# A change to a kernel

A Trainium2 kernel in raw Bass. Each change is traced through the code before it is run; then its result is given, and at the end why.

## The inputs

The reference program's inputs, by name, type and shape:

~~~text
r_x: int32 [2048, 24]
L0_rec_emb: float32 [24001, 32]
L0_rec_se_w1: float32 [3, 24]
L0_rec_se_w2: float32 [24, 3]
L0_rec_bl_W: float32 [276, 32, 32]
L0_rec_bl_b: float32 [276, 32]
L0_rec_w1: float32 [17664, 64]
L0_rec_b1: float32 [64]
L0_rec_g1: float32 [64]
L0_rec_be1: float32 [64]
L0_rec_w2: float32 [64, 32]
L0_rec_b2: float32 [32]
L0_rec_g2: float32 [32]
L0_rec_be2: float32 [32]
L0_rec_w3: float32 [32, 1]
L0_rec_b3: float32 [1]
~~~

## The kernel

This version passes the check below.

~~~python
from contextlib import ExitStack
import concourse.bass as bass
from concourse import mybir
F32 = mybir.dt.float32
F32R = mybir.dt.float32r
I32 = mybir.dt.int32
ALU = mybir.AluOpType
ACT = mybir.ActivationFunctionType
PARTS = 128
FIELDS_PER_BLOCK = 4
CB = 512
BN_EPS = 1e-5
EV_BLOCKS = 10
NAT_BLOCKS = 4
STACK_SLOTS = 7
Q_SLOTS = 5
Y_SLOTS = 3
W_PIECES = 4
MLP_PIECES = 4
ROWS_AT = (14, 40, 58)
HIDDEN_AT = 62
HIDDEN_APART = 2
GATES_AT = (67, 68, 69)
FIRST_SPLIT_AT = 71
SPLIT_AT = {6: 1, 18: 2, 30: 3, 42: 4, 57: 5}
HIGH_LEAD = 5
def plan_groups(F):
    nb = F // FIELDS_PER_BLOCK
    first = [i * F - i * (i + 1) // 2 for i in range(F)]
    def pair(i, j):
        return first[i] + j - i - 1
    groups, placed, tiles = [], [], 0
    def full_groups(i):
        nonlocal tiles
        for J in range(i // 4 + 1, nb):
            for q in range(4):
                placed.append((pair(i, 4 * J + q), tiles, q, len(groups)))
            groups.append((J, [(i, tiles)], True))
            tiles += 1
    for I in range(nb):
        i0, i1, i2, i3 = range(4 * I, 4 * I + 4)
        full_groups(i0)
        full_groups(i1)
        if I == nb - 2:
            full_groups(i2)
            full_groups(i3)
        x_group = (I, [(i0, tiles), (i1, tiles + 1)], False)
        y_group = (I, [(i1, tiles + 2), (i2, tiles + 3)], False)
        first_tile, tiles = tiles, tiles + 4
        if I < nb - 2:
            x_at = len(groups)
            groups.append(x_group)
            full_groups(i2)
            y_at = len(groups)
            groups.append(y_group)
            full_groups(i3)
        elif I == nb - 2:
            x_at, y_at = len(groups), len(groups) + 1
            groups += [x_group, y_group]
        else:
            y_at, x_at = len(groups), len(groups) + 1
            groups += [y_group, x_group]
        for q, j in ((1, i1), (2, i2), (3, i3)):
            placed.append((pair(i0, j), first_tile, q, x_at))
        placed.append((pair(i1, i3), first_tile + 1, 0, x_at))
        placed.append((pair(i1, i2), first_tile + 2, 2, y_at))
        placed.append((pair(i2, i3), first_tile + 3, 3, y_at))
    return groups, placed, tiles
def lay_out(F, E, bl_W, bl_b, w1, se_w1, se_w2, b1, g1, be1, w2, b2, g2, be2, w3, b3):
    import numpy as np
    groups, placed, tiles = plan_groups(F)
    M1, M2 = w1.shape[1], w3.shape[0]
    R = se_w1.shape[0]
    pair_weights = np.zeros((E, 4 * tiles, E), bl_W.dtype)
    mlp_weights = np.zeros((4, E, len(groups), 2, M1), w1.dtype)
    biases = np.zeros((4, E, len(groups)), bl_b.dtype)
    w1_of_pair = w1.reshape(2, -1, E, M1)
    for p, tile, q, g in placed:
        pair_weights[:, 4 * tile + q, :] = bl_W[p]
        mlp_weights[q, :, g, :, :] = w1_of_pair[:, p].transpose(1, 0, 2)
        biases[q, :, g] = bl_b[p]
    pair_weights = pair_weights.reshape(E, W_PIECES, -1).transpose(1, 0, 2)
    down = np.repeat(se_w1.T.reshape(-1, 4, R).transpose(1, 0, 2), E, axis=0)
    up = np.zeros((4, E, F * E), se_w2.dtype)
    up[:, 0:R, :] = np.repeat(se_w2.T, E, axis=1)
    vectors1 = np.tile(np.stack([b1, g1, be1], axis=1), (2, 1))
    second = np.zeros((2, M1, 2, M2), w2.dtype)
    third = np.zeros((4, M2, 4), w3.dtype)
    for half in range(2):
        second[half, :, half, :] = w2
    for n in range(4):
        third[n, :, n] = w3[:, 0]
    vectors2 = np.tile(np.stack([b2, g2, be2, np.full_like(b2, b3[0])], axis=1), (2, 1))
    return {"pair_weights": pair_weights.reshape(PARTS, -1), "mlp_weights": mlp_weights.reshape(PARTS, -1),
            "biases": biases.reshape(PARTS, -1), "down": down.reshape(PARTS, -1), "up": up.reshape(PARTS, -1),
            "vectors1": vectors1, "vectors2": vectors2,
            "second": second.reshape(PARTS, -1), "third": third.reshape(PARTS, -1)}
def build(nc, x, emb, pair_weights, mlp_weights, biases, down, up, vectors1, vectors2, second, third, out):
    B, F = x.shape
    rows, E = emb.shape
    vocab = (rows - 1) // F
    M1, M2 = second.shape[0] // 2, second.shape[1] // 2
    NB = F // FIELDS_PER_BLOCK
    R = down.shape[1] // NB
    NCH = B // CB
    TB = CB // PARTS
    assert E * FIELDS_PER_BLOCK == PARTS and M1 == 64 and M2 == 32 and B == 4 * CB
    groups, _, NT = plan_groups(F)
    NG = len(groups)
    NPAIR = NB // 2
    users = sorted({i for _, parts, _ in groups for i, _ in parts})
    NU = len(users)
    first_of_field = {i: min(g for g, (_, parts, _) in enumerate(groups) if i in [a for a, _ in parts]) for i in users}
    last_of_field = {i: max(g for g, (_, parts, _) in enumerate(groups) if i in [a for a, _ in parts]) for i in users}
    last_full_of_block = {J: max([g for g, (b, _, f) in enumerate(groups) if b == J and f], default=None)
                          for J in range(NB)}
    last_of_block = {J: max(g for g, (b, _, _) in enumerate(groups) if b == J) for J in range(NB)}
    plain_steps = [("group", g) for g in range(NG)]
    full_steps = []
    for g in range(NG):
        full_steps += [("rows", k) for k in range(NPAIR) if ROWS_AT[k] == g]
        full_steps += [("gates", k) for k in range(NPAIR) if GATES_AT[k] == g]
        full_steps.append(("group", g))
    assert len(full_steps) % Y_SLOTS == 0 and NG % Y_SLOTS == 0
    steps = [(n, kind, k) for n in range(NCH) for kind, k in (full_steps if n < NCH - 1 else plain_steps)]
    def field_at(i, n):
        at = n * NU + users.index(i)
        return at, at % STACK_SLOTS
    def stack_landed(i, n):
        at, _ = field_at(i, n)
        return (at // STACK_SLOTS + 1) * 64
    def field_before(i, n):
        at, _ = field_at(i, n)
        return None if at < STACK_SLOTS else (users[(at - STACK_SLOTS) % NU], (at - STACK_SLOTS) // NU)
    def ev_slot(J, n):
        return (n * NB + J) % EV_BLOCKS
    def block_before(J, n):
        m = n * NB + J - EV_BLOCKS
        return None if m < 0 else (m % NB, m // NB)
    with ExitStack() as ctx:
        def sb(name, shape, dt=F32):
            return ctx.enter_context(nc.sbuf_tensor(name, shape, dt))
        def ps(name, shape, dt=F32):
            return ctx.enter_context(nc.psum_tensor(name, shape, dt))
        def sem(name):
            return ctx.enter_context(nc.semaphore(name))
        pairW = sb("pairW", [PARTS, NT * PARTS], F32R)
        mlpW = sb("mlpW", [PARTS, NG, 2, M1])
        pair_bias = sb("pair_bias", [PARTS, NG])
        gate_down = sb("gate_down", [PARTS, NB, R])
        gate_up = sb("gate_up", [PARTS, F * E], F32R)
        ident = sb("ident", [PARTS, PARTS])
        w2s = sb("w2s", [PARTS, 2 * M2])
        w3s = sb("w3s", [PARTS, 4])
        vec1 = sb("vec1", [PARTS, 3])
        vec2 = sb("vec2", [2 * M2, 4])
        b3s = vec2[0:4, 3:4]
        EV = sb("EV", [PARTS, EV_BLOCKS, 2, CB])
        Q = sb("Q", [PARTS, Q_SLOTS, 2, CB])
        HL = sb("HL", [PARTS, 2, 2, 2, CB], F32R)
        stack = sb("stack", [PARTS, STACK_SLOTS, 2, CB], F32R)
        nat = sb("nat", [PARTS, NAT_BLOCKS, TB, PARTS])
        a_stack = sb("a_stack", [PARTS, CB], F32R)
        H = sb("H", [PARTS, 2, CB])
        xs = sb("xs", [PARTS, B // PARTS, F], I32)
        field_base = sb("field_base", [PARTS, F], I32)
        stats1 = sb("stats1", [PARTS, 4 * 6])
        stats2 = sb("stats2", [2 * M2, NCH * 6])
        bn = sb("bn", [PARTS, 2, 8])
        WP = NT * PARTS // W_PIECES
        w_low = EV[:, 6:9, :, :].rearrange("p j s b -> p (j s b)")[:, 0:WP]
        w_high = Q[:].rearrange("p k s b -> p (k s b)")[:, 0:WP].bitcast(F32R)
        up_raw = EV[:, 9, :, :].rearrange("p s b -> p (s b)")[:, 0:F * E]
        act1 = HL[:, 0, 0, :, :].bitcast(F32)
        act2 = HL[:, 0, 1, 0, :].bitcast(F32)
        lin2 = HL[0:2 * M2, 1, 0, :, :].bitcast(F32)
        probs = HL[0:4, 1, 1, 0, :].bitcast(F32)
        Y = [ps(f"Y{k}", [PARTS, 2, CB]) for k in range(Y_SLOTS)]
        sums = [ps(f"sums{k}", [PARTS, CB]) for k in range(2)]
        def acc(n):
            return sums[n % 2]
        def hidden_even(n):
            return sums[n % 2][0:R, :]
        def hidden_odd(n):
            return sums[n % 2][PARTS // 2:PARTS // 2 + R, :]
        def z_of(n):
            return EV[0:R, ev_slot(0, n), 1, :]
        def half_sums(n):
            return EV[0:M1, ev_slot(NB - 1, n), 1, :]
        def h_of(n):
            return H[(n % 2) * M1:(n % 2 + 1) * M1, n // 2, :]
        x_in, base_done, idx_done = sem("x_in"), sem("base_done"), sem("idx_done")
        ident_clear, ident_done, a_clear = sem("ident_clear"), sem("ident_done"), sem("a_clear")
        up_in, hi_up, up_ready = sem("up_in"), sem("hi_up"), sem("up_ready")
        w_in, hi_w, lo_w, pairW_in = sem("w_in"), sem("hi_w"), sem("lo_w"), [sem(f"pairW_in{c}") for c in range(W_PIECES)]
        down_in, bias_in, vectors_in = sem("down_in"), sem("bias_in"), sem("vectors_in")
        mlpW_in = [sem(f"mlpW_in{c}") for c in range(MLP_PIECES)]
        gathered = [sem(f"gathered{k}") for k in range(NAT_BLOCKS)]
        t_done, en_ready, vn_ready = sem("t_done"), sem("en_ready"), sem("vn_ready")
        z_done, z_even, z_summed = sem("z_done"), sem("z_even"), sem("z_summed")
        a_high, a_ready, a_split, b_done = sem("a_high"), sem("a_ready"), sem("a_split"), sem("b_done")
        hi_ready, lo_ready = sem("hi_ready"), sem("lo_ready")
        stack_in = [sem(f"stack_in{s}") for s in range(STACK_SLOTS)]
        swapped = [sem(f"swapped{J}") for J in range(NB)]
        y_done, q_done, q_free = sem("y_done"), sem("q_done"), sem("q_free")
        halves_moved, h_ready, stats_taken = sem("halves_moved"), sem("h_ready"), sem("stats_taken")
        stat1, sd1, norm1, act1_done = sem("stat1"), sem("sd1"), sem("norm1"), sem("act1_done")
        lin2_done, lin2_ready = sem("lin2_done"), sem("lin2_ready")
        stat2, sd2, norm2, act2_done = sem("stat2"), sem("sd2"), sem("norm2"), sem("act2_done")
        out_lin, prob_done, stored = sem("out_lin"), sem("prob_done"), sem("stored")
        GATHERS = 16 * FIELDS_PER_BLOCK * TB
        def gathered_through(J, n):
            return ((n * NB + J) // NAT_BLOCKS + 1) * GATHERS
        def nat_slot(J, n):
            return (n * NB + J) % NAT_BLOCKS
        mlp_groups = [range(c * NG // MLP_PIECES, (c + 1) * NG // MLP_PIECES) for c in range(MLP_PIECES)]
        block = ctx.enter_context(nc.Block())
        @block.sync
        def _(sp):
            sp.dma_start(xs[:], x.rearrange("(t p) f -> p t f", p=PARTS)).then_inc(x_in, 16)
            sp.dma_start(w_low, pair_weights).then_inc(w_in, 16)
            sp.dma_start(up_raw, up).then_inc(up_in, 16)
            sp.dma_start(gate_down[:].rearrange("p j r -> p (j r)"), down).then_inc(down_in, 16)
            sp.dma_start(pair_bias[:], biases).then_inc(bias_in, 16)
            def spread_weights(c):
                cols = slice(c * WP, (c + 1) * WP)
                sp.wait_ge(hi_w, 1)
                for q in (0, 1):
                    sp.dma_start(pairW[q * E:(q + 1) * E, cols].bitcast(F32),
                                 w_high[c * E:(c + 1) * E, :].bitcast(F32)).then_inc(pairW_in[c], 16)
                sp.wait_ge(lo_w, 1)
                for q in (2, 3):
                    sp.dma_start(pairW[q * E:(q + 1) * E, cols].bitcast(F32),
                                 w_low[c * E:(c + 1) * E, :]).then_inc(pairW_in[c], 16)
            def load_mlp(c):
                part = slice(mlp_groups[c].start, mlp_groups[c].stop)
                sp.dma_start(mlpW[:, part, :, :].rearrange("p g a m -> p (g a m)"),
                             mlp_weights[:, part.start * 2 * M1:part.stop * 2 * M1]).then_inc(mlpW_in[c], 16)
            for c in range(W_PIECES):
                spread_weights(c)
                load_mlp(c)
            sp.dma_start(vec1[:], vectors1).then_inc(vectors_in, 16)
            sp.dma_start(vec2[:], vectors2).then_inc(vectors_in, 16)
            sp.dma_start(w2s[:], second).then_inc(vectors_in, 16)
            sp.dma_start(w3s[:], third).then_inc(vectors_in, 16)
            def build_stack(i, n):
                I, r = i // 4, i % 4
                at, slot = field_at(i, n)
                sp.wait_ge(lo_ready, n * NB + I + 1)
                if at >= STACK_SLOTS:
                    before, its_chunk = field_before(i, n)
                    sp.wait_ge(y_done, its_chunk * NG + last_of_field[before] + 1)
                for q in range(4):
                    sp.dma_start(stack[q * E:(q + 1) * E, slot, :, :].bitcast(F32),
                                 HL[r * E:(r + 1) * E, I % 2, :, q % 2, :].bitcast(F32)).then_inc(stack_in[slot], 16)
            def swap(J, n):
                sp.wait_ge(lo_ready, n * NB + J + 1)
                if last_full_of_block[J] is not None:
                    sp.wait_ge(q_done, n * NG + last_full_of_block[J] + 1)
                where = ev_slot(J, n)
                sp.dma_start(EV[0:E, where, :, :], EV[3 * E:4 * E, where, :, :]).then_inc(swapped[J], 16)
            low_at = {J: g for g, J in SPLIT_AT.items()}
            for n in range(NCH):
                for i in users[0:4]:
                    build_stack(i, n)
                swap(0, n)
                for g in range(NG):
                    for i in users[4:]:
                        freed = last_of_field[users[users.index(i) - STACK_SLOTS]] + 1 if users.index(i) >= STACK_SLOTS else 0
                        if g == max(low_at[i // 4], freed):
                            build_stack(i, n)
                    for J in range(1, NB):
                        if g == max(low_at[J], last_full_of_block[J] + 1):
                            swap(J, n)
            sp.wait_ge(prob_done, 1)
            sp.dma_start(out.rearrange("(n b) -> n b", b=CB), probs).then_inc(stored, 16)
            sp.wait_ge(stored, 16)
        @block.gpsimd
        def _(pool):
            nc.gpsimd.iota(field_base[:], pattern=[[vocab, F]], base=0, channel_multiplier=0
                           ).then_inc(base_done, 1)
            pool.wait_ge(ident_clear, 1)
            nc.gpsimd.affine_select(out=ident[:], in_=ident[:], compare_op=ALU.not_equal, fill=1.0, base=0,
                                    pattern=[[-1, PARTS]], channel_multiplier=1).then_inc(ident_done, 1)
            pool.wait_ge(base_done, 1)
            pool.wait_ge(x_in, 16)
            nc.gpsimd.tensor_tensor(xs[:], xs[:], field_base[:].unsqueeze(1).to_broadcast([PARTS, B // PARTS, F]),
                                    ALU.add).then_inc(idx_done, 1)
            pool.wait_ge(idx_done, 1)
            for n in range(NCH):
                for J in range(NB):
                    m = n * NB + J - NAT_BLOCKS
                    if m >= 0:
                        pool.wait_ge(t_done, m // 2 + 1)
                    for t in range(TB):
                        for r in range(FIELDS_PER_BLOCK):
                            f = FIELDS_PER_BLOCK * J + r
                            nc.gpsimd.indirect_dma_start(
                                nat[:, nat_slot(J, n), t, r * E:(r + 1) * E], None, emb,
                                bass.IndirectOffsetOnAxis(ap=xs[:, n * TB + t, f:f + 1], axis=0)
                            ).then_inc(gathered[nat_slot(J, n)], 16)
        @block.tensor
        def _(pe):
            def fill_rows(k, slot, n):
                for J in (2 * k, 2 * k + 1):
                    pe.wait_ge(gathered[nat_slot(J, n)], gathered_through(J, n))
                    for t in range(TB):
                        mm = nc.tensor.transpose(Y[slot][:, J % 2, t * PARTS:(t + 1) * PARTS],
                                                 nat[:, nat_slot(J, n), t, :], ident[:])
                mm.then_inc(t_done, 1)
            def gate_hidden(k, n):
                pe.wait_ge(en_ready, n * NPAIR + k + 1)
                if k == 0 and n >= 2:
                    pe.wait_ge(h_ready, n - 1)
                for J, to in ((2 * k, hidden_even(n)), (2 * k + 1, hidden_odd(n))):
                    mm = nc.tensor.matmul(to, gate_down[:, J, :], EV[:, ev_slot(J, n), 0, :],
                                          start=(k == 0), stop=(k == NPAIR - 1))
                if k == NPAIR - 1:
                    mm.then_inc(z_done, 1)
            def fill_gates(k, slot, n):
                if k == 0:
                    pe.wait_ge(a_split, 2 * n + 2)
                for J in (2 * k, 2 * k + 1):
                    mm = nc.tensor.matmul(Y[slot][:, J % 2, :], gate_up[:, J * PARTS:(J + 1) * PARTS], a_stack[:],
                                          start=True, stop=True)
                mm.then_inc(b_done, 1)
            def fill_products(g, slot, n):
                _, parts, _ = groups[g]
                for i, tile in parts:
                    if g == first_of_field[i]:
                        pe.wait_ge(stack_in[field_at(i, n)[1]], stack_landed(i, n))
                    if n == 0:
                        pe.wait_ge(pairW_in[tile * PARTS // WP], 64)
                for s in range(2):
                    for k, (i, tile) in enumerate(parts):
                        mm = nc.tensor.matmul(Y[slot][:, s, :], pairW[:, tile * PARTS:(tile + 1) * PARTS],
                                              stack[:, field_at(i, n)[1], s, :],
                                              start=(k == 0), stop=(k == len(parts) - 1))
                mm.then_inc(y_done, 1)
            def contract(g, n):
                if n == 0 and g in [part.start for part in mlp_groups]:
                    pe.wait_ge(mlpW_in[[part.start for part in mlp_groups].index(g)], 16)
                if g == 0:
                    pe.wait_ge(z_summed, n + 1)
                pe.wait_ge(q_done, n * NG + g + 1)
                where = (n * NG + g) % Q_SLOTS
                for s in range(2):
                    mm = nc.tensor.matmul(acc(n)[s * M1:(s + 1) * M1, :], mlpW[:, g, s, :], Q[:, where, s, :],
                                          start=(g == 0), stop=(g == NG - 1))
                mm.then_inc(q_free, 1)
            def fill(step, slot):
                n, kind, k = step
                if kind == "group":
                    fill_products(k, slot, n)
                elif kind == "rows":
                    fill_rows(k, slot, n + 1)
                else:
                    fill_gates(k, slot, n + 1)
            def wait_taken(step):
                n, kind, k = step
                if kind == "group":
                    pe.wait_ge(q_done, n * NG + k + 1)
                elif kind == "rows":
                    pe.wait_ge(en_ready, (n + 1) * NPAIR + k + 1)
                else:
                    pe.wait_ge(vn_ready, (n + 1) * NPAIR + k + 1)
            pe.wait_ge(ident_done, 1)
            pe.wait_ge(down_in, 16)
            for k in range(NPAIR):
                fill_rows(k, k, 0)
                if k:
                    gate_hidden(k - 1, 0)
            gate_hidden(NPAIR - 1, 0)
            pe.wait_ge(up_ready, 2)
            for k in range(NPAIR):
                fill_gates(k, k, 0)
            for k in range(Y_SLOTS):
                pe.wait_ge(vn_ready, k + 1)
                fill(steps[k], k)
            for c in range(0, len(steps), Y_SLOTS):
                for slot in range(Y_SLOTS):
                    if c + Y_SLOTS + slot < len(steps):
                        wait_taken(steps[c + slot])
                        fill(steps[c + Y_SLOTS + slot], slot)
                for n, kind, k in steps[c:c + Y_SLOTS]:
                    if kind == "group":
                        contract(k, n)
                    elif kind == "rows":
                        gate_hidden(k, n + 1)
            pe.wait_ge(vectors_in, 16 * 4)
            for k in range(2):
                pe.wait_ge(act1_done, k + 1)
                nc.tensor.matmul(Y[k][0:2 * M2, 0, :], w2s[:], act1[:, k, :],
                                 start=True, stop=True).then_inc(lin2_done, 1)
            pe.wait_ge(act2_done, 2)
            nc.tensor.matmul(Y[2][0:4, 0, :], w3s[:], act2, start=True, stop=True).then_inc(out_lin, 1)
        @block.scalar
        def _(act):
            act.wait_ge(w_in, 16)
            nc.scalar.copy(w_high, w_low).then_inc(hi_w, 1)
            act.wait_ge(up_in, 16)
            nc.scalar.copy(gate_up[:], up_raw).then_inc(hi_up, 1)
            def take_rows(k, slot, n):
                act.wait_ge(t_done, n * NPAIR + k + 1)
                for J in (2 * k, 2 * k + 1):
                    if n == 1 and J < 4:
                        for c in range(W_PIECES):
                            act.wait_ge(pairW_in[c], 64)
                        act.wait_ge(up_ready, 2)
                    if block_before(J, n) is not None:
                        old, its_chunk = block_before(J, n)
                        act.wait_ge(q_done, its_chunk * NG + last_of_block[old] + 1)
                        if old == NB - 1:
                            act.wait_ge(h_ready, its_chunk + 1)
                first = ev_slot(2 * k, n)
                nc.scalar.copy(EV[:, first:first + 2, 0, :], Y[slot][:]).then_inc(en_ready, 1)
            def hidden(n):
                act.wait_ge(z_done, n + 1)
                if n == 0:
                    act.wait_ge(a_clear, 1)
                else:
                    act.wait_ge(b_done, n * NPAIR)
                nc.scalar.copy(z_of(n), hidden_even(n)).then_inc(z_even, 1)
                act.wait_ge(z_summed, n + 1)
                for q in range(2):
                    part = nc.scalar.activation(a_stack[q * E:q * E + R, :], z_of(n), ACT.Relu, scale=1.0 / E)
                part.then_inc(a_high, 1)
                act.wait_ge(a_high, n + 1)
                nc.scalar.activation(z_of(n), z_of(n), ACT.Relu, scale=1.0 / E).then_inc(a_ready, 1)
            def high(J, n):
                if J == 0:
                    act.wait_ge(vn_ready, n * NPAIR + 1)
                else:
                    act.wait_ge(vn_ready, n * NPAIR + J // 2 + 1)
                m = n * NB + J - 2
                if m >= 0:
                    for i in users:
                        if i // 4 == m % NB:
                            act.wait_ge(stack_in[field_at(i, m // NB)[1]], stack_landed(i, m // NB))
                nc.scalar.copy(HL[:, J % 2, :, 0, :], EV[:, ev_slot(J, n), :, :]).then_inc(hi_ready, 1)
            def move_halves(n):
                act.wait_ge(q_free, (n + 1) * NG)
                nc.scalar.activation(half_sums(n), acc(n)[M1:2 * M1, :], ACT.Identity, bias=vec1[M1:2 * M1, 0:1]
                                     ).then_inc(halves_moved, 1)
            for k in range(NPAIR):
                take_rows(k, k, 0)
            hidden(0)
            high(0, 0)
            act.wait_ge(vectors_in, 16 * 4)
            for c, (n, kind, k) in enumerate(steps):
                if kind == "rows":
                    take_rows(k, c % Y_SLOTS, n + 1)
                elif kind == "group":
                    for g, J in SPLIT_AT.items():
                        if k == max(0, g - HIGH_LEAD):
                            high(J, n)
                    if n < NCH - 1 and k == HIDDEN_AT:
                        hidden(n + 1)
                    if n < NCH - 1 and k == FIRST_SPLIT_AT:
                        high(0, n + 1)
                    if n and k == 0:
                        move_halves(n - 1)
            move_halves(NCH - 1)
            def take_root(layer, stat, sd, width):
                act.wait_ge(stat, 2)
                nc.scalar.activation(bn[0:width, layer, 3:4], bn[0:width, layer, 2:3], ACT.Sqrt).then_inc(sd, 1)
            take_root(0, stat1, sd1, PARTS)
            act.wait_ge(norm1, 4)
            for k in range(2):
                nc.scalar.activation(act1[:, k, :], H[:, k, :], ACT.Relu,
                                     scale=bn[:, 0, 5:6], bias=bn[:, 0, 7:8]).then_inc(act1_done, 1)
            for k in range(2):
                act.wait_ge(lin2_done, k + 1)
                nc.scalar.activation(lin2[:, k, :], Y[k][0:2 * M2, 0, :], ACT.Identity, bias=vec2[:, 0:1]
                                     ).then_inc(lin2_ready, 1)
            take_root(1, stat2, sd2, 2 * M2)
            act.wait_ge(norm2, 4)
            for k in range(2):
                nc.scalar.activation(act2[k * 2 * M2:(k + 1) * 2 * M2, :], lin2[:, k, :], ACT.Relu,
                                     scale=bn[0:2 * M2, 1, 5:6], bias=bn[0:2 * M2, 1, 7:8]).then_inc(act2_done, 1)
            act.wait_ge(out_lin, 1)
            nc.scalar.activation(probs, Y[2][0:4, 0, :], ACT.Sigmoid, bias=b3s).then_inc(prob_done, 1)
        @block.vector
        def _(dve):
            nc.vector.memset(ident[:], 0.0).then_inc(ident_clear, 1)
            nc.vector.memset(a_stack[:].bitcast(F32), 0.0).then_inc(a_clear, 1)
            dve.wait_ge(hi_w, 1)
            nc.vector.tensor_tensor(w_low.bitcast(F32R), w_low, w_high.bitcast(F32), ALU.subtract).then_inc(lo_w, 1)
            dve.wait_ge(hi_up, 1)
            for q in (1, 3):
                part = gate_up[q * E:(q + 1) * E, :]
                nc.vector.tensor_tensor(part, up_raw[q * E:(q + 1) * E, :], part.bitcast(F32), ALU.subtract
                                        ).then_inc(up_ready, 1)
            def sum_hidden(n):
                dve.wait_ge(z_even, n + 1)
                nc.vector.tensor_tensor(z_of(n), hidden_odd(n), z_of(n), ALU.add).then_inc(z_summed, 1)
            def split_hidden(n):
                dve.wait_ge(a_ready, n + 1)
                for q in (2, 3):
                    nc.vector.tensor_tensor(a_stack[q * E:q * E + R, :], z_of(n),
                                            a_stack[0:R, :].bitcast(F32), ALU.subtract).then_inc(a_split, 1)
            def gate_blocks(k, slot, n):
                dve.wait_ge(b_done, n * NPAIR + k + 1)
                first = ev_slot(2 * k, n)
                nc.vector.scalar_tensor_tensor(out=EV[:, first:first + 2, 1, :], in0=Y[slot][:], scalar=0.0,
                                               in1=EV[:, first:first + 2, 0, :], op0=ALU.max, op1=ALU.mult
                                               ).then_inc(vn_ready, 1)
            def low(J, n):
                dve.wait_ge(hi_ready, n * NB + J + 1)
                nc.vector.tensor_tensor(HL[:, J % 2, :, 1, :], EV[:, ev_slot(J, n), :, :],
                                        HL[:, J % 2, :, 0, :].bitcast(F32), ALU.subtract).then_inc(lo_ready, 1)
            def multiply(g, slot, n):
                J, parts, full = groups[g]
                is_y = not full and parts[0][0] % FIELDS_PER_BLOCK == 1
                if full:
                    dve.wait_ge(vn_ready, n * NPAIR + J // 2 + 1)
                elif not is_y:
                    dve.wait_ge(swapped[J], (n + 1) * 16)
                dve.wait_ge(y_done, n * NG + g + 1)
                at = n * NG + g
                if at >= Q_SLOTS:
                    dve.wait_ge(q_free, at - Q_SLOTS + 1)
                else:
                    for c in range(W_PIECES):
                        dve.wait_ge(pairW_in[c], 64)
                part = slice(2 * E if is_y else 0, PARTS)
                nc.vector.scalar_tensor_tensor(out=Q[part, at % Q_SLOTS, :, :], in0=Y[slot][part],
                                               scalar=pair_bias[part, g:g + 1],
                                               in1=EV[part, ev_slot(J, n), :, :], op0=ALU.add, op1=ALU.mult
                                               ).then_inc(q_done, 1)
            def add_halves(n):
                dve.wait_ge(halves_moved, n + 1)
                nc.vector.tensor_tensor(h_of(n), acc(n)[0:M1, :], half_sums(n), ALU.add).then_inc(h_ready, 1)
            def chunk_stats(n):
                dve.wait_ge(h_ready, n + 1)
                half = slice((n % 2) * M1, (n % 2 + 1) * M1)
                nc.vector.bn_stats(stats1[half, (n // 2) * 6:(n // 2 + 1) * 6], h_of(n)).then_inc(stats_taken, 1)
            sum_hidden(0)
            split_hidden(0)
            for k in range(NPAIR):
                gate_blocks(k, k, 0)
            low(0, 0)
            dve.wait_ge(bias_in, 16)
            for c, (n, kind, k) in enumerate(steps):
                if kind == "gates":
                    gate_blocks(k, c % Y_SLOTS, n + 1)
                elif kind == "group":
                    if k in SPLIT_AT:
                        low(SPLIT_AT[k], n)
                    if n < NCH - 1 and k == HIDDEN_AT:
                        sum_hidden(n + 1)
                    if n < NCH - 1 and k == HIDDEN_AT + HIDDEN_APART:
                        split_hidden(n + 1)
                    if n and k == Y_SLOTS:
                        add_halves(n - 1)
                        chunk_stats(n - 1)
                    multiply(k, c % Y_SLOTS, n)
                    if n < NCH - 1 and k == FIRST_SPLIT_AT:
                        low(0, n + 1)
            add_halves(NCH - 1)
            chunk_stats(NCH - 1)
            dve.wait_ge(vectors_in, 16 * 4)
            for layer, (stat, sd, norm, stats, vec, width) in enumerate((
                    (stat1, sd1, norm1, stats1, vec1, PARTS), (stat2, sd2, norm2, stats2, vec2, 2 * M2))):
                half = width // 2
                if layer == 1:
                    for k in range(2):
                        dve.wait_ge(lin2_ready, k + 1)
                        nc.vector.bn_stats(stats[:, k * 6:(k + 1) * 6], lin2[:, k, :]).then_inc(stats_taken, 1)
                before = (0, NCH + 2)[layer]
                dve.wait_ge(stats_taken, (NCH, NCH + 4)[layer])
                for k in range(2):
                    nc.vector.tensor_copy(stats[k * half:(k + 1) * half, 12:24],
                                          stats[(1 - k) * half:(2 - k) * half, 0:12]).then_inc(stats_taken, 1)
                dve.wait_ge(stats_taken, (NCH + 2, NCH + 6)[layer])
                col = [bn[0:width, layer, k:k + 1] for k in range(8)]
                nc.vector.bn_aggr(bn[0:width, layer, 0:2], stats[:]).then_inc(stat, 1)
                dve.wait_ge(stat, 1)
                nc.vector.tensor_scalar(col[2], col[1], BN_EPS, None, ALU.add).then_inc(stat, 1)
                dve.wait_ge(sd, 1)
                nc.vector.reciprocal(col[4], col[3]).then_inc(norm, 1)
                dve.wait_ge(norm, 1)
                nc.vector.tensor_tensor(col[5], col[4], vec[0:width, 1:2], ALU.mult).then_inc(norm, 1)
                dve.wait_ge(norm, 2)
                nc.vector.tensor_tensor(col[6], col[5], col[0], ALU.mult).then_inc(norm, 1)
                dve.wait_ge(norm, 3)
                nc.vector.tensor_tensor(col[7], vec[0:width, 2:3], col[6], ALU.subtract).then_inc(norm, 1)
_PLACED = ["pair_weights", "mlp_weights", "biases", "down", "up", "vectors1", "vectors2", "second", "third"]
def kernel(**inputs):
    import numpy as np
    import concourse.bacc as bacc
    from concourse.bass_utils import run_bass_kernel_spmd
    nc = bacc.Bacc("TRN2", target_bir_lowering=False, num_devices=1)
    given = {name.removeprefix("L0_rec_"): np.asarray(a) for name, a in inputs.items()}
    F, E = given["r_x"].shape[1], given["emb"].shape[1]
    placed = lay_out(F, E, *[given[n] for n in ("bl_W", "bl_b", "w1", "se_w1", "se_w2", "b1", "g1", "be1",
                                                "w2", "b2", "g2", "be2", "w3", "b3")])
    arrays, args = {}, []
    for name, a in [("x", given["r_x"]), ("emb", given["emb"])] + [(n, placed[n]) for n in _PLACED]:
        a = np.ascontiguousarray(a)
        arrays[f"in_{name}"] = a
        args.append(nc.dram_tensor(f"in_{name}", a.shape, mybir.dt.from_np(a.dtype), kind="ExternalInput").ap())
    out = nc.dram_tensor("out_prob", (arrays["in_x"].shape[0],), F32, kind="ExternalOutput").ap()
    build(nc, *args, out)
    r = run_bass_kernel_spmd(nc, [arrays], core_ids=[0])
    return r.results[0]["out_prob"]
~~~

## The check

Each version is built for the chip and then run in the instruction-level simulator with its race detector on. The run must end, and the outputs must be finite and agree with the reference within bounds. A version can fail by a data race, a semaphore race, a deadlock, NaN or inf, wrong values, a read of memory that it has not written, or a refusal by the build. The simulator fills memory that was never written with NaN and refuses most reads of bytes that still belong to an earlier tile.

## Change 1, to the kernel above

~~~diff
--- before.py
+++ after.py
@@ -4,6 +4,8 @@
 F32 = mybir.dt.float32
 F32R = mybir.dt.float32r
 I32 = mybir.dt.int32
+F16 = mybir.dt.float16
+BF16 = mybir.dt.bfloat16
 ALU = mybir.AluOpType
 ACT = mybir.ActivationFunctionType
 PARTS = 128
@@ -17,11 +19,16 @@
 Y_SLOTS = 3
 W_PIECES = 4
 MLP_PIECES = 4
-ROWS_AT = (14, 40, 58)
-HIDDEN_AT = 62
+PICK = 8
+TABLE_SLOTS = 3
+PART_SLOTS = 2
+HOT_SLOTS = 4
+SPREAD_SLOTS = 2
+ROWS_AT = ((8, 24, 54), (8, 30, 56), (14, 40, 58))
+HIDDEN_AT = (58, 60, 62)
 HIDDEN_APART = 2
-GATES_AT = (67, 68, 69)
-FIRST_SPLIT_AT = 71
+GATES_AT = ((63, 64, 65), (65, 66, 67), (67, 68, 69))
+FIRST_SPLIT_AT = (68, 69, 71)
 SPLIT_AT = {6: 1, 18: 2, 30: 3, 42: 4, 57: 5}
 HIGH_LEAD = 5
 def plan_groups(F):
@@ -116,13 +123,16 @@
                           for J in range(NB)}
     last_of_block = {J: max(g for g, (b, _, _) in enumerate(groups) if b == J) for J in range(NB)}
     plain_steps = [("group", g) for g in range(NG)]
-    full_steps = []
-    for g in range(NG):
-        full_steps += [("rows", k) for k in range(NPAIR) if ROWS_AT[k] == g]
-        full_steps += [("gates", k) for k in range(NPAIR) if GATES_AT[k] == g]
-        full_steps.append(("group", g))
-    assert len(full_steps) % Y_SLOTS == 0 and NG % Y_SLOTS == 0
-    steps = [(n, kind, k) for n in range(NCH) for kind, k in (full_steps if n < NCH - 1 else plain_steps)]
+    def full_steps(n):
+        found = []
+        for g in range(NG):
+            found += [("rows", k) for k in range(NPAIR) if ROWS_AT[n][k] == g]
+            found += [("gates", k) for k in range(NPAIR) if GATES_AT[n][k] == g]
+            found.append(("group", g))
+        assert len(found) % Y_SLOTS == 0
+        return found
+    assert NG % Y_SLOTS == 0
+    steps = [(n, kind, k) for n in range(NCH) for kind, k in (full_steps(n) if n < NCH - 1 else plain_steps)]
     def field_at(i, n):
         at = n * NU + users.index(i)
         return at, at % STACK_SLOTS
@@ -164,6 +174,7 @@
         H = sb("H", [PARTS, 2, CB])
         xs = sb("xs", [PARTS, B // PARTS, F], I32)
         field_base = sb("field_base", [PARTS, F], I32)
+        row_numbers = sb("row_numbers", [PARTS, PICK], I32)
         stats1 = sb("stats1", [PARTS, 4 * 6])
         stats2 = sb("stats2", [2 * M2, NCH * 6])
         bn = sb("bn", [PARTS, 2, 8])
@@ -171,6 +182,25 @@
         w_low = EV[:, 6:9, :, :].rearrange("p j s b -> p (j s b)")[:, 0:WP]
         w_high = Q[:].rearrange("p k s b -> p (k s b)")[:, 0:WP].bitcast(F32R)
         up_raw = EV[:, 9, :, :].rearrange("p s b -> p (s b)")[:, 0:F * E]
+        VP = vocab // PICK
+        TABLE = FIELDS_PER_BLOCK * PICK * E
+        HOT = FIELDS_PER_BLOCK * CB
+        spare_mlp = mlpW[:].rearrange("p g a m -> p (g a m)")[0:VP, NG // MLP_PIECES * 2 * M1:]
+        spare_hl = HL[:].rearrange("p j s k b -> p (j s k b)")
+        spare_q = Q[:].rearrange("p k s b -> p (k s b)")[0:VP, WP:]
+        tables = [spare_mlp[:, k * TABLE:(k + 1) * TABLE] for k in range(TABLE_SLOTS)]
+        rests = [spare_mlp[:, (TABLE_SLOTS + k) * TABLE:(TABLE_SLOTS + k + 1) * TABLE] for k in range(PART_SLOTS)]
+        lows_at = (TABLE_SLOTS + PART_SLOTS) * TABLE
+        lows = [spare_mlp[:, lows_at + k * TABLE // 2:lows_at + (k + 1) * TABLE // 2].bitcast(BF16)
+                for k in range(PART_SLOTS)]
+        hots = [spare_hl[0:VP, k * HOT // 2:(k + 1) * HOT // 2].bitcast(BF16) for k in range(HOT_SLOTS)]
+        spread_x = [spare_q[:, k * HOT // 2:(k + 1) * HOT // 2].bitcast(F16) for k in range(SPREAD_SLOTS)]
+        x_float = H[:, 0, 0:TB * F]
+        x_turned = H[0:F, 1, 0:CB // 2].bitcast(F16)
+        field_pick = H[0:F, 0, TB * F:TB * F + F // 2].bitcast(F16)
+        row_names = H[0:VP, 0, TB * F + F:TB * F + F + PICK]
+        def upper(words):
+            return words.bitcast(BF16).rearrange("p (n two) -> p n two", two=2)[:, :, 1]
         act1 = HL[:, 0, 0, :, :].bitcast(F32)
         act2 = HL[:, 0, 1, 0, :].bitcast(F32)
         lin2 = HL[0:2 * M2, 1, 0, :, :].bitcast(F32)
@@ -190,6 +220,12 @@
         def h_of(n):
             return H[(n % 2) * M1:(n % 2 + 1) * M1, n // 2, :]
         x_in, base_done, idx_done = sem("x_in"), sem("base_done"), sem("idx_done")
+        names_done, names_ready, x_floated, pick_ready = sem("names_done"), sem("names_ready"), sem("x_floated"), sem("pick_ready")
+        x_rows_done, x_turned_ready = sem("x_rows_done"), sem("x_turned_ready")
+        table_in = [sem(f"table_in{k}") for k in range(TABLE_SLOTS)]
+        rest_done, parts_ready = sem("rest_done"), sem("parts_ready")
+        spread_done, spread_ready = sem("spread_done"), sem("spread_ready")
+        hot_ready, hot_used = sem("hot_ready"), sem("hot_used")
         ident_clear, ident_done, a_clear = sem("ident_clear"), sem("ident_done"), sem("a_clear")
         up_in, hi_up, up_ready = sem("up_in"), sem("hi_up"), sem("up_ready")
         w_in, hi_w, lo_w, pairW_in = sem("w_in"), sem("hi_w"), sem("lo_w"), [sem(f"pairW_in{c}") for c in range(W_PIECES)]
@@ -210,16 +246,26 @@
         out_lin, prob_done, stored = sem("out_lin"), sem("prob_done"), sem("stored")
         GATHERS = 16 * FIELDS_PER_BLOCK * TB
         def gathered_through(J, n):
-            return ((n * NB + J) // NAT_BLOCKS + 1) * GATHERS
+            return (((n - 1) * NB + J) // NAT_BLOCKS + 1) * GATHERS
         def nat_slot(J, n):
-            return (n * NB + J) % NAT_BLOCKS
+            return ((n - 1) * NB + J) % NAT_BLOCKS
         mlp_groups = [range(c * NG // MLP_PIECES, (c + 1) * NG // MLP_PIECES) for c in range(MLP_PIECES)]
         block = ctx.enter_context(nc.Block())
         @block.sync
         def _(sp):
             sp.dma_start(xs[:], x.rearrange("(t p) f -> p t f", p=PARTS)).then_inc(x_in, 16)
+            def load_table(J):
+                if J >= TABLE_SLOTS:
+                    sp.wait_ge(hot_used, PICK * (J - TABLE_SLOTS + 1))
+                first = J * FIELDS_PER_BLOCK * vocab
+                sp.dma_start(tables[J % TABLE_SLOTS].rearrange("p (f k) -> p f k", f=FIELDS_PER_BLOCK),
+                             emb[first:first + FIELDS_PER_BLOCK * vocab, :].rearrange(
+                                 "(f p k) e -> p f (k e)", f=FIELDS_PER_BLOCK, p=VP)).then_inc(table_in[J % TABLE_SLOTS], 16)
+            load_table(0)
+            load_table(1)
             sp.dma_start(w_low, pair_weights).then_inc(w_in, 16)
             sp.dma_start(up_raw, up).then_inc(up_in, 16)
+            load_table(2)
             sp.dma_start(gate_down[:].rearrange("p j r -> p (j r)"), down).then_inc(down_in, 16)
             sp.dma_start(pair_bias[:], biases).then_inc(bias_in, 16)
             def spread_weights(c):
@@ -236,8 +282,13 @@
                 part = slice(mlp_groups[c].start, mlp_groups[c].stop)
                 sp.dma_start(mlpW[:, part, :, :].rearrange("p g a m -> p (g a m)"),
                              mlp_weights[:, part.start * 2 * M1:part.stop * 2 * M1]).then_inc(mlpW_in[c], 16)
+            load_mlp(0)
             for c in range(W_PIECES):
                 spread_weights(c)
+                if c + TABLE_SLOTS < NB:
+                    load_table(c + TABLE_SLOTS)
+            sp.wait_ge(hot_used, PICK * NB)
+            for c in range(1, MLP_PIECES):
                 load_mlp(c)
             sp.dma_start(vec1[:], vectors1).then_inc(vectors_in, 16)
             sp.dma_start(vec2[:], vectors2).then_inc(vectors_in, 16)
@@ -277,19 +328,22 @@
             sp.wait_ge(stored, 16)
         @block.gpsimd
         def _(pool):
-            nc.gpsimd.iota(field_base[:], pattern=[[vocab, F]], base=0, channel_multiplier=0
-                           ).then_inc(base_done, 1)
             pool.wait_ge(ident_clear, 1)
             nc.gpsimd.affine_select(out=ident[:], in_=ident[:], compare_op=ALU.not_equal, fill=1.0, base=0,
                                     pattern=[[-1, PARTS]], channel_multiplier=1).then_inc(ident_done, 1)
+            nc.gpsimd.iota(row_numbers[:], pattern=[[1, PICK]], base=0, channel_multiplier=PICK
+                           ).then_inc(names_done, 1)
+            nc.gpsimd.iota(field_base[:], pattern=[[vocab, F]], base=0, channel_multiplier=0
+                           ).then_inc(base_done, 1)
             pool.wait_ge(base_done, 1)
             pool.wait_ge(x_in, 16)
-            nc.gpsimd.tensor_tensor(xs[:], xs[:], field_base[:].unsqueeze(1).to_broadcast([PARTS, B // PARTS, F]),
+            later = xs[:, TB:, :]
+            nc.gpsimd.tensor_tensor(later, later, field_base[:].unsqueeze(1).to_broadcast([PARTS, B // PARTS - TB, F]),
                                     ALU.add).then_inc(idx_done, 1)
             pool.wait_ge(idx_done, 1)
-            for n in range(NCH):
+            for n in range(1, NCH):
                 for J in range(NB):
-                    m = n * NB + J - NAT_BLOCKS
+                    m = (n - 1) * NB + J - NAT_BLOCKS
                     if m >= 0:
                         pool.wait_ge(t_done, m // 2 + 1)
                     for t in range(TB):
@@ -365,10 +419,45 @@
                 else:
                     pe.wait_ge(vn_ready, (n + 1) * NPAIR + k + 1)
             pe.wait_ge(ident_done, 1)
-            pe.wait_ge(down_in, 16)
+            pe.wait_ge(x_floated, 1)
+            for t in range(TB):
+                mm = nc.tensor.transpose(Y[1][0:F, 0, t * PARTS:(t + 1) * PARTS], x_float[:, t * F:(t + 1) * F], ident[:])
+            mm.then_inc(x_rows_done, 1)
+            def spread_rows(u):
+                if u:
+                    pe.wait_ge(spread_ready, u)
+                for k in range(2):
+                    f = 2 * u + k
+                    mm = nc.tensor.matmul(Y[2][0:VP, k, :], field_pick[:, f:f + 1].to_broadcast([F, VP]), x_turned,
+                                          start=True, stop=True)
+                mm.then_inc(spread_done, 1)
+            def pick_rows(J):
+                slot = (J // 2) % 2
+                pe.wait_ge(parts_ready, J + 1)
+                if J == 4:
+                    pe.wait_ge(en_ready, 1)
+                parts = (upper(tables[J % TABLE_SLOTS]), upper(rests[J % PART_SLOTS]), lows[J % PART_SLOTS])
+                for k in range(PICK):
+                    if k % 4 == 0 and J + 1 < NB:
+                        spread_rows(2 * (J + 1) + k // 4)
+                    pe.wait_ge(hot_ready, J * PICK + k + 1)
+                    for a, part in enumerate(parts):
+                        for r in range(FIELDS_PER_BLOCK):
+                            at = (r * PICK + k) * E
+                            mm = nc.tensor.matmul(Y[slot][r * E:(r + 1) * E, J % 2, :], part[:, at:at + E],
+                                                  hots[(J * PICK + k) % HOT_SLOTS][:, r * CB:(r + 1) * CB],
+                                                  start=(k == 0 and a == 0), stop=(k == PICK - 1 and a == len(parts) - 1))
+                    mm.then_inc(hot_used, 1)
+            pe.wait_ge(pick_ready, 1)
+            pe.wait_ge(x_turned_ready, 1)
+            spread_rows(0)
+            spread_rows(1)
             for k in range(NPAIR):
-                fill_rows(k, k, 0)
-                if k:
+                pick_rows(2 * k)
+                pick_rows(2 * k + 1)
+                if k == 0:
+                    pe.wait_ge(down_in, 16)
+                else:
                     gate_hidden(k - 1, 0)
             gate_hidden(NPAIR - 1, 0)
             pe.wait_ge(up_ready, 2)
@@ -396,12 +485,20 @@
             nc.tensor.matmul(Y[2][0:4, 0, :], w3s[:], act2, start=True, stop=True).then_inc(out_lin, 1)
         @block.scalar
         def _(act):
-            act.wait_ge(w_in, 16)
-            nc.scalar.copy(w_high, w_low).then_inc(hi_w, 1)
-            act.wait_ge(up_in, 16)
-            nc.scalar.copy(gate_up[:], up_raw).then_inc(hi_up, 1)
+            act.wait_ge(x_rows_done, 1)
+            nc.scalar.copy(x_turned, Y[1][0:F, 0, :]).then_inc(x_turned_ready, 1)
+            def take_spread(u):
+                J, k = u // 2, u % 2
+                act.wait_ge(spread_done, u + 1)
+                if J >= SPREAD_SLOTS:
+                    act.wait_ge(hot_ready, PICK * (J - SPREAD_SLOTS + 1))
+                nc.scalar.copy(spread_x[J % SPREAD_SLOTS][:, k * 2 * CB:(k + 1) * 2 * CB],
+                               Y[2][0:VP].rearrange("p s b -> p (s b)")).then_inc(spread_ready, 1)
             def take_rows(k, slot, n):
-                act.wait_ge(t_done, n * NPAIR + k + 1)
+                if n == 0:
+                    act.wait_ge(hot_used, 2 * PICK * (k + 1))
+                else:
+                    act.wait_ge(t_done, (n - 1) * NPAIR + k + 1)
                 for J in (2 * k, 2 * k + 1):
                     if n == 1 and J < 4:
                         for c in range(W_PIECES):
@@ -442,8 +539,19 @@
                 act.wait_ge(q_free, (n + 1) * NG)
                 nc.scalar.activation(half_sums(n), acc(n)[M1:2 * M1, :], ACT.Identity, bias=vec1[M1:2 * M1, 0:1]
                                      ).then_inc(halves_moved, 1)
-            for k in range(NPAIR):
-                take_rows(k, k, 0)
+            for J in range(NB):
+                if J == 2:
+                    act.wait_ge(w_in, 16)
+                    nc.scalar.copy(w_high, w_low).then_inc(hi_w, 1)
+                    act.wait_ge(up_in, 16)
+                    nc.scalar.copy(gate_up[:], up_raw).then_inc(hi_up, 1)
+                take_spread(2 * J)
+                take_spread(2 * J + 1)
+                if J == 3:
+                    take_rows(0, 0, 0)
+                if J == 5:
+                    take_rows(1, 1, 0)
+            take_rows(2, 0, 0)
             hidden(0)
             high(0, 0)
             act.wait_ge(vectors_in, 16 * 4)
@@ -454,9 +562,9 @@
                     for g, J in SPLIT_AT.items():
                         if k == max(0, g - HIGH_LEAD):
                             high(J, n)
-                    if n < NCH - 1 and k == HIDDEN_AT:
+                    if n < NCH - 1 and k == HIDDEN_AT[n]:
                         hidden(n + 1)
-                    if n < NCH - 1 and k == FIRST_SPLIT_AT:
+                    if n < NCH - 1 and k == FIRST_SPLIT_AT[n]:
                         high(0, n + 1)
                     if n and k == 0:
                         move_halves(n - 1)
@@ -484,13 +592,40 @@
         def _(dve):
             nc.vector.memset(ident[:], 0.0).then_inc(ident_clear, 1)
             nc.vector.memset(a_stack[:].bitcast(F32), 0.0).then_inc(a_clear, 1)
-            dve.wait_ge(hi_w, 1)
-            nc.vector.tensor_tensor(w_low.bitcast(F32R), w_low, w_high.bitcast(F32), ALU.subtract).then_inc(lo_w, 1)
-            dve.wait_ge(hi_up, 1)
-            for q in (1, 3):
-                part = gate_up[q * E:(q + 1) * E, :]
-                nc.vector.tensor_tensor(part, up_raw[q * E:(q + 1) * E, :], part.bitcast(F32), ALU.subtract
-                                        ).then_inc(up_ready, 1)
+            dve.wait_ge(x_in, 16)
+            nc.vector.tensor_copy(x_float, xs[:, 0:TB, :].rearrange("p t f -> p (t f)")).then_inc(x_floated, 1)
+            dve.wait_ge(ident_done, 1)
+            nc.vector.tensor_copy(field_pick, ident[0:F, 0:F]).then_inc(pick_ready, 1)
+            dve.wait_ge(names_done, 1)
+            nc.vector.tensor_copy(row_names, row_numbers[0:VP, :]).then_inc(names_ready, 1)
+            dve.wait_ge(names_ready, 1)
+            def cut_table(J):
+                dve.wait_ge(table_in[J % TABLE_SLOTS], 16 * (J // TABLE_SLOTS + 1))
+                if J >= PART_SLOTS:
+                    dve.wait_ge(hot_used, PICK * (J - PART_SLOTS + 1))
+                table, rest = tables[J % TABLE_SLOTS], rests[J % PART_SLOTS]
+                nc.vector.tensor_tensor(rest, table, upper(table), ALU.subtract).then_inc(rest_done, 1)
+                dve.wait_ge(rest_done, J + 1)
+                nc.vector.tensor_tensor(lows[J % PART_SLOTS], rest, upper(rest), ALU.subtract).then_inc(parts_ready, 1)
+            cut_table(0)
+            for J in range(NB):
+                dve.wait_ge(spread_ready, 2 * (J + 1))
+                for k in range(PICK):
+                    at = J * PICK + k
+                    if k == 4 and J + 1 < NB:
+                        cut_table(J + 1)
+                    if at >= HOT_SLOTS:
+                        dve.wait_ge(hot_used, at - HOT_SLOTS + 1)
+                    nc.vector.tensor_scalar(hots[at % HOT_SLOTS], spread_x[J % SPREAD_SLOTS], row_names[:, k:k + 1], None,
+                                            ALU.is_equal).then_inc(hot_ready, 1)
+                if J == 2:
+                    dve.wait_ge(hi_w, 1)
+                    nc.vector.tensor_tensor(w_low.bitcast(F32R), w_low, w_high.bitcast(F32), ALU.subtract).then_inc(lo_w, 1)
+                    dve.wait_ge(hi_up, 1)
+                    for q in (1, 3):
+                        part = gate_up[q * E:(q + 1) * E, :]
+                        nc.vector.tensor_tensor(part, up_raw[q * E:(q + 1) * E, :], part.bitcast(F32), ALU.subtract
+                                                ).then_inc(up_ready, 1)
             def sum_hidden(n):
                 dve.wait_ge(z_even, n + 1)
                 nc.vector.tensor_tensor(z_of(n), hidden_odd(n), z_of(n), ALU.add).then_inc(z_summed, 1)
@@ -547,15 +682,15 @@
                 elif kind == "group":
                     if k in SPLIT_AT:
                         low(SPLIT_AT[k], n)
-                    if n < NCH - 1 and k == HIDDEN_AT:
+                    if n < NCH - 1 and k == HIDDEN_AT[n]:
                         sum_hidden(n + 1)
-                    if n < NCH - 1 and k == HIDDEN_AT + HIDDEN_APART:
+                    if n < NCH - 1 and k == HIDDEN_AT[n] + HIDDEN_APART:
                         split_hidden(n + 1)
                     if n and k == Y_SLOTS:
                         add_halves(n - 1)
                         chunk_stats(n - 1)
                     multiply(k, c % Y_SLOTS, n)
-                    if n < NCH - 1 and k == FIRST_SPLIT_AT:
+                    if n < NCH - 1 and k == FIRST_SPLIT_AT[n]:
                         low(0, n + 1)
             add_halves(NCH - 1)
             chunk_stats(NCH - 1)
~~~

### Trace

1. The diff in order.
- Imports: adds F16 and BF16. Constants: PICK=8, TABLE_SLOTS=3, PART_SLOTS=2, HOT_SLOTS=4, SPREAD_SLOTS=2. ROWS_AT, HIDDEN_AT, GATES_AT and FIRST_SPLIT_AT become per chunk.
- `full_steps` becomes a function of n.
- Buffers: `row_numbers` is new. Views: tables, rests and lows in `mlpW`; hots in `HL`; spread_x in `Q`; x_float, x_turned, field_pick and row_names in `H`.
- New semaphores: names, x, pick, table, rest, parts, spread and hot.
- `gathered_through` and `nat_slot` count from chunk 1.
- SP: `load_table` calls among the weight loads; `load_mlp(1..3)` moved behind `hot_used`.
- Pool: offsets are added only to `xs[:, TB:, :]`; gathers start at chunk 1.
- PE: chunk 0 rows come from one-hot matmuls (`spread_rows`, `pick_rows`) into Y[0], Y[1] and Y[2].
- ACT: `take_spread`; the `hi_w` and `hi_up` copies move to J == 2.
- DVE: `cut_table`, the hots loop, and the `lo_w` and `up_ready` subtracts move to the end of J == 2.

2. Sizes. ROWS_AT has three entries per chunk, so NPAIR=3, NB=6 and F=24. E=32, TB=4. Full groups number 4·(5+4+3+2+1)=60, plus 12, so NG=72. NT=60+24=84 and WP=84·128/4=2688. Full steps number 72+6=78, divisible by 3. Own SBUF growth is 32 bytes. VP = vocab/8 must be at most 128.

3. Do the views fit and stay apart? `spare_mlp` starts at 18·128=2304 of 9216 words, leaving 6912. The use is 5·1024 + 2·512 = 6144. `load_mlp(0)` writes words 0..2303 only. `spare_q` has 5120-2688=2432 words and uses 2048, beside `w_high` in 0..2687. Hots fill 4·1024 = 4096 words, exactly HL. In H plane 0: 0..95 floats, 96..107 pick, 120..127 names. x_turned is in plane 1. Nothing overlaps.

4. Is the arithmetic right? `upper(table)` takes the high half-word of each fp32 word, a truncation. `rest` and `lows` hold the residues, so three bf16 parts restore 24 bits. Row number p·8+k matches `iota` with channel_multiplier=PICK and the "(f p k) e" split. fp16 holds integers up to 2048 exactly, enough for VP ≤ 128. `xs[:, 0:TB, :]` stays raw, since Pool adds only to `later`. The values are right.

5. PSUM bits. Each `pick_rows` output is `Y[slot][r * E:(r + 1) * E, J % 2, :]`, one quadrant per r, with start only at k == 0, a == 0. The Trainium skill's PSUM page gives the cleared region as bank × quadrants written, so the four interleaved groups do not clear each other. The 32-column tiles start at 0/32/64/96, which the TensorE page allows. Y[1] is first used for the x transpose; its overwrite at J=2 follows `pe.wait_ge(x_turned_ready, 1)`.

6. Y[2] reuse: `spread_rows(u)` waits `spread_ready` ≥ u, so the previous copy has left. Spread_x: `take_spread` at J=2 waits hot_ready ≥ 8, all compares of J=0. Hots: at=4 waits hot_used ≥ 1. These waits cover the slots. Y[0] at J=4 waits en_ready ≥ 1, which `take_rows(0, 0, 0)` gives after hot_used ≥ 16.

7. Do the engines progress at J=0? DVE runs `cut_table(0)`, needing table_in[0] ≥ 16 from `load_table(0)`. PE issues spread 0 and 1, ACT takes them, and DVE makes hots 0..3. Then `cut_table(1)` needs table_in[1] ≥ 16, issued third on SP. PE picks k=0..7, spreading u=2 and 3. hot_used reaches 8.

8. J=1: at k=4, `cut_table(2)` waits table_in[2] ≥ 16. `load_table(2)` is issued before `spread_weights`, with no wait. It also waits hot_used ≥ 8, already reached. hot_used goes to 16.

9. J=2: at k=4 `if k == 4 and J + 1 < NB` calls `cut_table(3)`. This waits table_in[0] ≥ 16·(3//3+1) = 32. Who issues the second load into slot 0? Only `load_table(3)`, on SP.

10. SP's order: `load_mlp(0)`, then for c=0 `spread_weights(0)` and only afterwards `load_table(c + TABLE_SLOTS)`, that is `load_table(3)`. Inside `spread_weights(0)`: `sp.wait_ge(hi_w, 1)`, two DMAs, then `sp.wait_ge(lo_w, 1)`. ACT gives hi_w at its own J == 2, before `take_spread(4)`, needing only w_in, so that wait passes. SP then stands at lo_w.

11. Who increments `lo_w`? Only the DVE subtract of `w_low` and `w_high` under `if J == 2:`. That block is indented beside the k loop, so it comes after all eight compares of J=2. DVE is one in-order program and stands at k=4 in `cut_table(3)`. It waits for table_in[0]=32; SP waits for lo_w=1; lo_w comes later on DVE. table_in[0] stays at 16. The cycle is closed.

12. Could another path raise either value? `table_in[0]` is incremented only by loads J=0 and J=3. The hot_used ≥ 8 wait in `load_table(3)` would pass, but SP never reaches it. No timing changes this: both waits are unconditional. PE consumes hots 16..19 and then stops at hot_ready ≥ 21, so ACT, PE and the rest starve as well.

13. Remaining places. Later table loads and `load_mlp(1..3)` stand behind the same blocked SP program. Pool's gathers for chunk 1 stop at slot reuse, waiting for `t_done`. No certain refusal shows up: the fp16 and bf16 matmul pairs match in dtype, writes into PSUM come from TensorE as fp32, and DVE operands start at partition 0.

14. Weighing: views, values, PSUM groups and slot waits hold for the work before the stop, and no race was found there. The cycle between SP (`lo_w`) and DVE (`table_in[0]` ≥ 32) is certain on every schedule once NB=6. The forecast is a deadlock in the chunk 0 preparation at J=2. What could pre-empt it is an unseen builder rule about the new views or the broadcast stationary operand.

Verdict before the run: it deadlocks (chance of passing: 3 in 100).

### Result

The version deadlocked.

~~~text
DeadlockException: Deadlock detected!
simulate(): machine quiescent with 40 timeline(s) still parked — deadlock:
  core 0 I-1903: parked on SemWait { wait: SyncWait { sync_type: semaphore, id: 116, ant_name: Some("hot_ready"), wait_mode: sem_ge_imm, wait_value: Some(21), wait_reg: None }, receive_overhead_ns: 29 }
  core 0 I-1921: parked on Devic
~~~

## Trying a fix

Steps 10 and 11 found this cycle. The message's `hot_ready` 21 is 2·8+4+1, the compare behind `cut_table(3)`; the second line is cut at "Devic". `load_table(3)` must precede the `lo_w` wait; moving it there leaves the engines' work unchanged.

~~~diff
--- before.py
+++ after.py
@@ -285,7 +285,7 @@
             load_mlp(0)
             for c in range(W_PIECES):
-                spread_weights(c)
                 if c + TABLE_SLOTS < NB:
                     load_table(c + TABLE_SLOTS)
+                spread_weights(c)
             sp.wait_ge(hot_used, PICK * NB)
             for c in range(1, MLP_PIECES):
~~~

`load_table(3)` now waits only for `hot_used` 8, which J=0 supplies, so `table_in[0]` reaches 32 and DVE reaches `lo_w`. Tables 4 and 5 need counts 16 and 24, both reachable without later SP work. Slot reuse keeps its waits and no space is added. The risk is a value error or race in the unreached chunk 0 tail or the new step placements; the recount found none. Chance of passing: 87 in 100.

The patched version passed the check.

The pass confirms the cycle as the cause and shows no second fault behind it in the simulator; the patched version was not run on a chip. The patch cures the order and keeps every wait and all of the change. It gives up some freedom: the first weight DMAs of `spread_weights(0)`, formerly free to start at `hi_w`, now also stand behind `hot_used` ≥ 8. The same line moves tables 4 and 5, so `spread_weights(2)` now stands behind `hot_used` ≥ 24. The "must" of the try is too strict: placing DVE's `lo_w` subtract before `cut_table(3)` would break the same cycle (not run).

## Why change 1 failed

The deciding rule comes from the code: each engine's program runs its waits in order, so two engines stop for good when each one's awaited increment lies behind the other's wait. Before the change, DVE's subtract for `lo_w` waited only for `hi_w`, and no DVE wait ahead of it needed a load that SP had still to issue. A chip would hang too (not run).

The trace in hindsight. Steps 9 to 11 decided it, and step 12 also foretold the reported `hot_ready` wait. Step 13's clause that DVE operands start at partition 0 holds for the new DVE instructions only; the moved `up_ready` subtracts start at partitions 32 and 96, as before the change.

NB=6 in step 2 was inferred from the three entries per chunk in `ROWS_AT`. Step 14 left open a builder rule about the views or the broadcast operand; the run reached the simulator, so the build did not refuse them. The patched version keeps those views and passes, which supports steps 3 to 6 in the simulator only.

To carry over. When a ring-buffered load is placed among an in-order queue's existing waits, check for each load that no wait ahead of it needs an increment that can come only after the consumer has passed its wait for that load. Such an increment may stand later in the consumer's own program or be reached through other engines.
